# A change to a kernel

A Trainium2 kernel in raw Bass. Each change is traced through the code before it is run; then its result is given, and at the end why.

## The inputs

From the reference program:

~~~python
kernel_name = 'mk_gnn_preln_d4_gnn_r16_a962d7'
~~~

The reference program's inputs, by name, type and shape:

~~~text
x: float32 [6250, 128]
src: int32 [100000]
dst: int32 [100000]
edge_attr_3: float32 [100000, 3]
L0_gnn_W1: float32 [128, 128]
L0_gnn_b1: float32 [128]
L0_gnn_W2: float32 [128, 128]
L0_gnn_b2: float32 [128]
L2_gnn_W: float32 [128, 128]
L2_gnn_b: float32 [128]
L3_gnn_W1: float32 [131, 128]
L3_gnn_b1: float32 [128]
L3_gnn_W2: float32 [128, 128]
L3_gnn_b2: float32 [128]
L3_gnn_gamma: float32 [128]
L3_gnn_beta: float32 [128]
~~~

## The kernel

This version passes the check below. Parts that the changes do not touch are left out, as marked.

~~~python
import math
import concourse.bass as bass
from concourse import mybir
from contextlib import ExitStack
P = 128
N_NODES = 6250
N_EDGES = 100000
D_EDGE = 3
TILES = 4
CHUNK = TILES * P
CHUNKS = math.ceil(N_EDGES / CHUNK)
DST_ROW = CHUNK // 2
# ... lines 13 to 15 left out
NB = math.ceil(BLOCKS / GROUP) * GROUP
GROUPS = NB // GROUP
STEPS = CHUNKS + BLOCKS - 1
RING = 7
LAG = 3
PIECES = 4
PIECE = NB // PIECES
# ... lines 23 to 25 left out
LONG = 12
HOTS = 4
LOADED = 8
CAPS = 8
CAP_DIM = P // CAPS
# ... lines 31 to 37 left out
CONV1, CONV2, CAPS1, CAPS2, CAPS3, MEAN, EDGE = range(7)
PASSES = range(7)
GATHERS = (CONV1, CONV2, CAPS1, MEAN, EDGE)
SLOTS = {CONV1: FAR, CONV2: FAR, CAPS1: RING, CAPS2: RING, CAPS3: RING, MEAN: FAR, EDGE: FAR}
def uses_before(p, j, kind):
    return sum(CHUNKS // SLOTS[g] for g in kind if g < p and j < SLOTS[g])
def tiles_before(p, j):
    ends = sum((CHUNKS - 1) % SLOTS[g] == j for g in GATHERS if g < p)
    return uses_before(p, j, GATHERS) * TILES - ends * (TILES - LAST_TILES)
def build(nc, x_in, src_in, dst_in, dst_rows_in, row_last_in, last_row_in, last_col_in, attr_rows, w1, b1, w2, b2, w_mean, b_mean,
# ... lines 48 to 54 left out
    with ctx:
# ... lines 56 to 59 left out
        def sem(name):
            return ctx.enter_context(nc.semaphore(name))
        x = sb("x", [P, NB, P])
        h = sb("h", [P, NB, P])
        acc = sb("acc", [P, NB, P])
        u_parts = sb("u_parts", [P, NB, 3, P], bf16)
# ... lines 66 to 100 left out
        before = sb("before", [P, 2, 256])
# ... lines 102 to 139 left out
        share_p = [beside[:, 3 * P + i * TILES * CAPS:3 * P + (i + 1) * TILES * CAPS] for i in range(2)]
        caps_p = ps_c[:, 0:GROUP * CAPS]
# ... lines 142 to 149 left out
        tables = {p: nc.dram_tensor(f"table{p}", [NB * P, P], fp32, kind="Internal").ap() for p in GATHERS}
# ... lines 151 to 224 left out
        h_in = [sem(f"h_in{q}") for q in range(PIECES)]
# ... lines 226 to 230 left out
        root_out = sem("root_out")
        moments_ready = sem("moments_ready")
        blocks_normed = sem("blocks_normed")
        squared = sem("squared")
        caps_summed = sem("caps_summed")
# ... lines 236 to 241 stand in the diff
        x_flat, h_flat, acc_flat = (buf[:, :, :].rearrange("p b f -> p (b f)") for buf in (x, h, acc))
        sums_in = {CONV1: acc_flat, CONV2: h_flat, CAPS1: x_flat, CAPS2: x_flat, CAPS3: x_flat,
                   MEAN: acc_flat, EDGE: acc_flat}
        parts_flat = u_parts[:, :, :, :].rearrange("p b k f -> p (b k f)")
        WE_attr_flat = WE_attr[:, :, :].rearrange("k t f -> k (t f)")
        ENGINE = mybir.EngineType
# ... lines 248 to 262 left out
        class Step:
            def __init__(self, s0, k, at):
                self.s0, self.k, self.at = s0, k, at
                self.fixed = isinstance(s0, int)
# ... lines 267 to 270 left out
            def in_rounds(self, each, c):
                c += self.k // UNROLL * each
                if self.fixed:
# ... lines 274 to 289 left out
        def over_steps(eng, engine, body, lag, unroll=UNROLL, fixed=1, reach=None, ends=0, tables=True,
                       before=None, behind=None, tail=True):
            reach = lag if reach is None else reach
            window = UNROLL * max(1, math.ceil(reach / UNROLL))
            def values(s0, n):
                return chunks_of(engine, s0, n) if tables else None
            def one_tail(one, k, chunks, reach=window):
                s = steps_from(eng, STEPS, k + 1)[k]
                one(s, STEPS + k, lambda d, k=k: chunks[reach + k - d], lambda d, k=k: d > k)
            def rounds(s0, k0, n, back):
                left = max([one[1] for one in (before, behind) if one is not None], default=0)
                old = isinstance(s0, int) and s0 < left
                past = UNROLL * math.ceil(left / UNROLL)
                old_chunks = values(STEPS - past, past) if old else None
                chunks = values(s0 - back if back else s0, back + n)
                for k, s in enumerate(steps_from(eng, s0, n)):
                    if old and before is not None and s + 0 < before[1]:
                        one_tail(before[0], s + 0, old_chunks, past)
                    body(s, k0 + k, lambda d, k=k: chunks[back + k - d], lambda d, s=s: not s.fixed or s + 0 >= d)
                    if old and behind is not None and s + 0 < behind[1]:
                        one_tail(behind[0], s + 0, old_chunks, past)
            heads = next(n for n in range(max(fixed, window // UNROLL, math.ceil(lag / UNROLL)), STEPS)
                         if (STEPS - (n + ends) * UNROLL) % unroll == 0)
            for head in range(heads):
                rounds(head * UNROLL, head * UNROLL, UNROLL, min(head * UNROLL, window))
            with eng.Fori(0, (STEPS - (heads + ends) * UNROLL) // unroll) as g:
                rounds(g * unroll + heads * UNROLL, heads * UNROLL, unroll, window)
            for end in range(ends):
                s0 = STEPS - (ends - end) * UNROLL
                rounds(s0, s0, UNROLL, window)
            if lag and tail:
                chunks = values(STEPS - window, window)
                for k in range(lag):
                    one_tail(body, k, chunks)
        def on(k, age):
            return (k - age) % UNROLL == 0
        def blocks_at(eng, s, age, chunk):
            at = s.back(age)
            first = block_of(at, chunk(age))
            return ds(first if at.fixed else eng.snap(first), GROUP)
        def starts(s, age):
            return s.fixed and s + 0 == age
        assert GROUPS % 2 == 1 and UNROLL % HOTS == 0
        messages_at = [msg[:, i, :] for i in range(3)] + [before[:, :, :].rearrange("p g n -> p (g n)")]
        caps_cols = [ps_c[:, q * PIECE * CAPS:(q + 1) * PIECE * CAPS] for q in range(PIECES)]
        assert PIECES * PIECE * CAPS <= 512 and PIECES == 4
# ... lines 336 to 342 stand in the diff
                for n, a in ((1, CAPS1), (2, CAPS2), (3, CAPS3)):
                    for q in range(PIECES):
# ... lines 345 to 361 stand in the diff
                messages_at[buf].rearrange("p (c d) -> p c d", d=CAP_DIM),
                ring_flat[:, ds(ring_at(chunk), TILES * P)].rearrange("p (c d) -> p c d", d=CAP_DIM),
                shares.unsqueeze(2).to_broadcast([P, TILES * CAPS, CAP_DIM]), ALU.mult)
        hot_pairs = [hots[:, i, :, :] for i in range(HOTS)] + \
            [w[:, i, :, :].rearrange("p t f -> p (t f)").bitcast(bf16).rearrange("p (i n) -> p i n", i=2)
# ... lines 367 to 372 left out
        LOOP_FROM = PIECE_HEAD * UNROLL
        def hots_there(s, n):
            at = s + 0 if s.fixed else LOOP_FROM + s.k
            used = (n - 1) * (STEPS // LOADED + (at % LOADED >= STEPS % LOADED))
            count = 16 * (at // LOADED + 1 + used)
            return count if s.fixed else s.at((LOADED, count - 16 * LOOP_FROM // LOADED))
# ... lines 379 to 381 left out
        def piece(buf, q):
            return buf[:, q * PIECE:(q + 1) * PIECE]
        def group_block(buf, g, t):
            return buf[:, ds(g * GROUP, GROUP), :][:, t, :]
# ... lines 386 to 389 left out
        def near(b):
            half, at = divmod(b, NB // 2)
            place = acc[:, :, :].rearrange("p b f -> p (b f)") if half == 0 else \
                tmp.rearrange("p b f -> p (b f)")
            return place[:, at * DST_ROW:(at + 1) * DST_ROW].bitcast(i32)
        SPLIT_ORDER = sorted(((i, q) for i in range(3) for q in range(PIECES)),
                             key=lambda iq: (2 * iq[0] + iq[1], -iq[0]))
        PART_ORDER = [iq for iq in SPLIT_ORDER if iq[0] < 2]
# ... lines 398 to 407 left out
        def _(sp):
# ... lines 409 to 422 left out
            def load_attr(half, which):
                sp.dma_start(attr[:, half * RING * P:(half + 1) * RING * P],
                             attr_rows[ds(which, 1), :, :].rearrange("h k n -> (h k) n"))\
                  .then_inc(attr_in[half], 16)
            for half in range(FAR // RING):
                load_attr(half, half)
            sp.wait_ge(tabs_ready, 1)
            for p in PASSES:
                loads = p in (CAPS2, CAPS3)
                if p in (CONV1, MEAN):
                    source = acc if p == CONV1 else h
                    for i, (g0, g1) in enumerate(CUTS):
# ... lines 435 to 437 left out
                        elif g1 <= NORM_GROUPS:
# ... lines 439 to 443 left out
                if p == CAPS1:
                    sp.wait_ge(rows_stored, 16 * WINDOWS * 2)
                    for q in range(PIECES):
                        b0, b1 = q * PIECE, min((q + 1) * PIECE, BLOCKS)
# ... lines 448 to 467 left out
                def keys_of(c0, n):
                    return nc.values_load_multi_w_load_instructions(
                        key_row[0:1, ds(c0, n)], engines=[ENGINE.SP], min_val=0,
                        max_val=STEPS - 1, skip_runtime_bounds_check_because=BY_TABLE)[1]
                def far_round(q, first, last=False, p=p):
                    c0 = q * FAR
                    for half in range(2):
                        frees = not first or half
                        if frees:
                            keys = keys_of(c0 + (half - 1) * RING, RING)
                        if p == EDGE:
                            sp.wait_ge(attr_in[half], q * 16 + 16)
                            sp.sem_inc(attr_there, RING)
                        for j in range(RING):
                            publish(half * RING + j, q, last)
                            if frees:
                                free(keys[j], None, None)
                        if p == EDGE and frees and not (last and half):
                            load_attr(1 - half, q * 2 + (1 + half))
                def round_of(q, first, last=False, p=p, loads=loads):
# ... lines 488 to 490 left out
                    for j in range(RING):
# ... lines 492 to 494 left out
                        if loads:
# ... lines 496 to 499 left out
                            elif p == CAPS3 or j >= RING - LAG:
# ... lines 501 to 528 left out
            for g0, g1 in CUTS:
                sp.wait_ge(out_ready, g1)
                sp.dma_start(out.rearrange("p (b f) -> p b f", f=P)[:, g0 * GROUP:g1 * GROUP, :],
                             acc[:, g0 * GROUP:g1 * GROUP, :]).then_inc(stored, 16)
            sp.wait_ge(stored, 16 * len(CUTS))
        @block.gpsimd
        def _(pool):
# ... lines 536 to 559 left out
                      .then_inc(near_in[q], 16)
            pool.wait_ge(src_loaded, 16)
            def messages(m, past=None):
                G = STEPS * (CAPS1 + m)
                def body(s, k, chunk, have):
                    if have(0):
# ... lines 566 to 577 stand in the diff
                    nc.gpsimd.tensor_tensor(to, sums_out[k % len(sums_out)], to, ALU.add)\
                      .then_inc(step_added, 1)
                def make(s, k, chunk):
                    if k % 2 == 0:
                        at = k % HOTS
                        pool.wait_ge(exp_inverted, s + (G + 2))
                        pool.wait_ge(msg_ready, s + (G - 2))
                        nc.gpsimd.tensor_tensor(
                            prob_n[:, at:at + 2, :].rearrange("p i (t c) -> p (i t) c", c=CAPS),
                            prob[:, at:at + 2, :].rearrange("p i (t c) -> p (i t) c", c=CAPS),
                            psums[:, at:at + 2, :].rearrange("p i t -> p (i t)").unsqueeze(2)
                            .to_broadcast([P, 2 * TILES, CAPS]), ALU.mult).then_inc(share_ready, 2)
                    if m == 1 and s.fixed and s + 0 < 2:
                        pool.wait_ge(step_summed, s + (G - 1))
                    else:
# ... lines 593 to 599 stand in the diff
                slots = SLOTS[p]
                if before_this:
                    pool.wait_ge(slot_free, before_this)
                if p in (CONV1, MEAN):
                    pool.wait_ge(table_stored, 16 * len(CUTS) * (1 if p == CONV1 else 2))
# ... lines 605 to 616 left out
            for g in range(GROUPS):
                pool.wait_ge(out_scaled, g + 1)
                at = slice(g * GROUP, (g + 1) * GROUP)
                nc.gpsimd.tensor_tensor(acc[:, at, :], acc[:, at, :], h[:, at, :], ALU.add).then_inc(out_ready, 1)
        @block.tensor
        def _(pe):
# ... lines 623 to 670 left out
            def sum_step(s, k, p, rows, sums=ps_sum, read=step_added, hots_of=None):
                pe.wait_ge(hot_ready, s + (1 + STEPS * p))
                if not (s.fixed and s + STEPS * p < len(sums)):
                    pe.wait_ge(read, s + (STEPS * p + 1 - len(sums)))
                for t in range(TILES):
                    last = nc.tensor.matmul(sums[k % len(sums)][:, 0:P], lhsT=(onehot[:, k % HOTS, :, :] if hots_of is None else hots_of)[:, t, :],
                                            rhs=rows(t), start=(t == 0), stop=(t == TILES - 1))
                last.then_inc(step_summed, 1)
            def plain_pass(p, m, weights):
                product_age = 6 if p == MEAN else 5
                def body(s, k, chunk, have):
# ... lines 682 to 693 left out
                over_steps(pe, ENGINE.PE, body, 9 if p == MEAN else product_age, reach=0)
            def caps_pass(n, p, past=None):
                G = STEPS * p
                lag = SUM_LAG[p]
                back = 1 if p == CAPS1 else 0
# ... lines 699 to 706 stand in the diff
                                last = nc.tensor.transpose(ps_t[k % 2][:, t * P:(t + 1) * P],
                                                           hots[:, k % HOTS, 0, t * P:(t + 1) * P],
                                                           ident16[:, :])
                            last.then_inc(turned, 1)
                        else:
# ... lines 712 to 726 left out
                    if have(lag):
                        if p == CAPS2 and s.fixed and s + 0 < lag + 2:
# ... lines 729 to 735 left out
                over_steps(pe, ENGINE.PE, body, lag, LOADED, PIECE_HEAD if n else 1,
                           before=past if p == CAPS2 else None, behind=past if p == CAPS3 else None,
                           tail=p == CAPS3)
                return body, lag
            def edge_pass():
                G = STEPS * EDGE
                def body(s, k, chunk, have):
# ... lines 743 to 755 left out
                over_steps(pe, ENGINE.PE, body, 8, reach=2)
# ... lines 757 to 761 left out
            pe.wait_ge(part_out, len(PART_ORDER))
            pe.wait_ge(rest_out, len(PART_ORDER))
            past = caps_pass(0, CAPS1)
            past = caps_pass(1, CAPS2, past)
            caps_pass(2, CAPS3, past)
# ... lines 767 to 769 left out
        def _(act):
            roots = [0]
            def root(buf):
                roots[0] += 1
                act.wait_ge(root_in, roots[0])
                nc.scalar.activation(buf, buf, ACT.Sqrt).then_inc(root_out, 1)
            def copy_turned(s, m, age):
# ... lines 777 to 780 left out
                nc.scalar.activation(win_t.rearrange("p t f -> p (t f)"), ps_a[:, :], ACT.Copy)\
                  .then_inc(win_copied, UNROLL)
            def copy_rows(s, age):
# ... lines 784 to 787 left out
                nc.scalar.activation(row_t.rearrange("p t f -> p (t f)"), ps_c[:, :], ACT.Copy)\
# ... lines 789 to 805 left out
            def plain_pass(p, m):
                def rows_of(q, win):
                    return tables[q].rearrange("(b p) f -> p b f", p=P)[:, win, :]
                def body(s, k, chunk, have):
# ... lines 810 to 816 left out
                    if p != CONV1 and on(k, 9) and have(9):
# ... lines 818 to 823 left out
                        norm_window(s, m - 1, 9, (acc if p == CONV2 else h)[:, win, :], win, ACT.Relu)
                        if p == CONV2:
                            act.wait_ge(win_normed, s.back(9) + UNROLL)
                            nc.scalar.activation(win_sq.rearrange("p t f -> p (t f)"),
                                                 win_h.rearrange("p t f -> p (t f)"), ACT.Square)\
# ... lines 829 to 844 left out
                over_steps(act, ENGINE.Activation, body, {CONV1: 9, CONV2: 11, MEAN: 11}[p])
# ... lines 846 to 857 left out
                for t in range(GROUP):
                    last = nc.scalar.activation(group_block(to, g, t), group_block(source, g, t), func,
                                                bias=group_block(shift_cols, g, t),
                                                scale=group_block(rstd_cols, g, t))
                last.then_inc(blocks_normed, 1)
# ... lines 863 to 894 stand in the diff
                            if n:
                                act.wait_ge(caps_normed, PIECES * (n - 1) + q + 1)
                            else:
                                act.wait_ge(h_in[q], 16)
                        else:
                            act.wait_ge(rest_out, len(PART_ORDER) * n + PART_ORDER.index((i - 1, q)) + 1)
                        if i < 2:
                            nc.scalar.activation(piece(u_parts, q)[:, :, i, :],
                                                 piece(buf if i == 0 else x, q), ACT.Copy)\
                              .then_inc(part_out, 1)
                        else:
                            nc.scalar.activation(piece(x, q), piece(h, q), ACT.Copy)\
                              .then_inc(acc_started, 1)
# ... lines 908 to 926 left out
            def first_caps(s, k, chunk, have):
                G = STEPS * CAPS1
                if have(0):
                    if not (s.fixed and s + 0 < HOTS):
                        act.wait_ge(hots_saved[k % HOTS], s.in_rounds(16, 0))
                    act.wait_ge(hot_ready, s + (G + 1))
                    nc.scalar.activation(hots[:, k % HOTS, 0, :],
                                         first_hots[k % LOADED].rearrange("p t f -> p (t f)"),
                                         ACT.Copy).then_inc(hot16_ready, 1)
                if have(2):
                    save(s.back(2), k - 2)
                if have(1):
                    act.wait_ge(turned, s + G)
                    nc.scalar.activation(hots[:, (k - 1) % HOTS, 1, :], ps_t[(k - 1) % 2][:, :], ACT.Copy)\
# ... lines 941 to 945 left out
                if s.fixed and s + 0 < STEPS:
                    piece_work(s, CAPS1)
            def later_caps(n, p):
                G = STEPS * p
                def body(s, k, chunk, have):
                    if p == CAPS2 and s.fixed and s + 0 == 2:
# ... lines 952 to 956 left out
                    if have(1):
                        act.wait_ge(logit_ready, s + G)
                        if p == CAPS2 and s.fixed and s + 0 <= 2:
# ... lines 960 to 966 left out
                        nc.scalar.activation(onehot[:, (k - 1) % HOTS, :, :].rearrange("p t f -> p (t f)"),
                                             hot_pairs[hot_pair(n, k - 1)][:, 0, :], ACT.Copy)\
                          .then_inc(hot_ready, 1)
                        if not (s.fixed and s + (LOADED - 1) >= STEPS):
                            act.wait_ge(hot_ready, s + G)
                            load(s.back(1 - LOADED), n, k + LOADED - 1)
                        elif p == CAPS2:
# ... lines 974 to 976 left out
                    if have(4):
                        act.wait_ge(step_summed, s + (G - 3))
                        act.wait_ge(step_added, s + (G - 7))
                        nc.scalar.activation(sums_out[k % len(sums_out)], four_sums[k % len(four_sums)][:, 0:P],
                                             ACT.Copy).then_inc(sum_out, 1)
                    if s.fixed and s + 0 < STEPS:
                        piece_work(s, p)
                return body
            over_steps(act, ENGINE.Activation, first_caps, 2, LOADED, ends=8, tables=False, tail=False)
# ... lines 986 to 989 left out
            over_steps(act, ENGINE.Activation, second_caps, 4, LOADED, PIECE_HEAD, ends=8, tables=False,
                       before=(first_caps, 2), tail=False)
            over_steps(act, ENGINE.Activation, third_caps, 4, LOADED, PIECE_HEAD, ends=8, tables=False,
                       behind=(second_caps, 4))
            caps_root(3, 2)
            for i, (b0, b1) in enumerate(MOMENT_PARTS):
                if i == 2:
                    caps_root(3, 3)
                    norm_groups(x, h, ACT.Relu, 6, NORM_GROUPS)
                root(small[:, 2, b0:b1])
                norms[0] += 1
# ... lines 1001 to 1008 stand in the diff
            norm_groups(h, x, ACT.Relu, 0, GROUPS)
            act.sem_inc(attr_t_ready, STEPS * EDGE)
            act.sem_inc(msg_ready, STEPS)
            G = STEPS * EDGE
            def body(s, k, chunk, have):
                if have(0):
# ... lines 1015 to 1017 left out
                    nc.scalar.activation(attr_t[0:TILES * D_EDGE, k % 2, :],
                                         attr[:, ds((chunk(0) % FAR) * P, P)], ACT.Copy)\
# ... lines 1020 to 1031 left out
            over_steps(act, ENGINE.Activation, body, 11)
            norm_rows(x, acc, groups=0)
            for g in SCALAR_NORMS:
                act.wait_ge(y_in[g // 4], 16)
                norm_group(x, acc, ACT.Identity, g)
        @block.vector
        def _(dve):
            links = [0]
            V = nc.vector
            def link(ins):
                links[0] += 1
                ins.then_inc(chain, 1)
                dve.wait_ge(chain, links[0])
            def each_group(body, first=0):
                with dve.Fori(first, GROUPS) as g:
                    for t in range(GROUP):
                        last = body(g, t)
# ... lines 1049 to 1059 left out
            def moments(buf, g, t):
                return V.bn_stats(group_block(stats, g, t), group_block(buf, g, t))
            norms = [0]
            def layernorm(b0, b1):
                mean_e, var_e, mean_o, var_o = (stats[:, b0:b1, i] for i in (1, 2, 4, 5))
                total, diff, var, rstd, shift = (small[:, i, b0:b1] for i in range(5))
                V.tensor_tensor(total, mean_e, mean_o, ALU.add)
                link(V.tensor_tensor(diff, mean_e, mean_o, ALU.subtract))
                V.tensor_tensor(var, var_e, var_o, ALU.add)
                link(V.tensor_tensor(rstd, diff, diff, ALU.mult))
                link(V.scalar_tensor_tensor(out=diff, in0=rstd, scalar=P / 4.0, in1=var, op0=ALU.mult,
                                            op1=ALU.add))
                V.tensor_scalar(var, diff, 1.0 / P, LN_EPS, ALU.mult, ALU.add).then_inc(root_in, 1)
                root()
                link(V.reciprocal(rstd, var))
# ... lines 1075 to 1087 left out
            def biased(s, m, age, bias):
                product = product_of(s, m, age)
                V.tensor_tensor(product, product, per_feature(bias, GROUP), ALU.add)\
# ... lines 1091 to 1093 left out
            def window_moments(s, m, n, age, rows):
# ... lines 1095 to 1104 left out
                V.tensor_tensor(diff, mean_e, mean_o, ALU.subtract)
                V.tensor_tensor(total, mean_e, mean_o, ALU.add)
                V.tensor_tensor(var, var_e, var_o, ALU.add).then_inc(win_spread, UNROLL)
# ... lines 1108 to 1110 left out
                V.scalar_tensor_tensor(out=diff, in0=square, scalar=P / 4.0, in1=var, op0=ALU.mult,
                                       op1=ALU.add).then_inc(win_mixed, UNROLL)
                dve.wait_ge(win_mixed, done)
                V.tensor_scalar(var, diff, 1.0 / P, LN_EPS, ALU.mult, ALU.add).then_inc(win_var, UNROLL)
# ... lines 1115 to 1122 left out
            def rows(buf, win):
                return per_row(buf[:, win], [P, GROUP, P])
            def hot(s, k, chunk, p):
                row0 = s + 0
                buffers = first_hots if p == CAPS1 else first_hots[0:HOTS]
                if p == CAPS1 and s.fixed and s + 0 < LOADED:
# ... lines 1129 to 1131 left out
                V.scalar_tensor_tensor(out=buffers[k % len(buffers)],
# ... lines 1133 to 1135 left out
                                       op0=ALU.add, op1=ALU.is_equal).then_inc(hot_ready, 1)
# ... lines 1137 to 1147 left out
            def plain_pass(p, window, lag):
                ahead = len(plain_sums) - 1
                def body(s, k, chunk, have):
# ... lines 1151 to 1160 left out
            link(V.tensor_copy(row_last, row_last_i))
            for q in range(GROUPS):
                for b in range(q * GROUP, (q + 1) * GROUP):
                    at = b % PIECE * DST_ROWS
                    last = V.tensor_scalar(less_rows[:, at:at + DST_ROWS], row_last, node_id[:, b:b + 1],
                                           0.0, ALU.is_lt, ALU.add, accum_out=found[:, b:b + 1])
                link(last)
# ... lines 1168 to 1172 left out
            link(V.tensor_scalar(tmp_col[:, :], last_col[:, :], 7, None, ALU.logical_shift_right))
            V.tensor_scalar(low_row[:, :], tmp_row[:, :], float(BLOCKS - 1), None, ALU.min)
            link(V.tensor_scalar(low_col[:, :], tmp_col[:, :], float(BLOCKS - 1), None, ALU.min))
            V.tensor_tensor(key_row[:, :], low_row[:, :], iota[0:1, 0:CHUNKS], ALU.add)
            link(V.tensor_tensor(key_col[:, :], low_col[:, :], iota_c[:, :], ALU.add))
# ... lines 1178 to 1182 left out
            V.scalar_tensor_tensor(out=minus_block[:, :], in0=iota[:, :], scalar=-1.0, in1=ps_a[:, 0:256],
                                   op0=ALU.mult, op1=ALU.add)
            link(V.tensor_scalar(small[:, 6, 0:1], iota[:, 0:1], 1.0, None, ALU.mult))
# ... lines 1186 to 1190 left out
            def nearest(q):
                dve.wait_ge(near_in[q], 16 * GROUP)
                for b in range(q * GROUP, (q + 1) * GROUP):
                    at = b % PIECE * DST_ROW
                    last = V.tensor_scalar(less[:, at:at + DST_ROW], near(b), node_id[:, b:b + 1], 0.0,
                                           ALU.is_lt, ALU.add, accum_out=below[:, b:b + 1])
                link(last)
            def degrees(i, known):
                b0, b1 = DEG_PARTS[i]
                cols = slice(b0 + i, known)
                V.scalar_tensor_tensor(out=first_edge[:, cols], in0=found[:, cols], scalar=float(DST_ROW),
                                       in1=below[:, cols], op0=ALU.mult, op1=ALU.add).then_inc(first_ready, 1)
                part = slice(b0, b1)
                dve.wait_ge(next_first, i + 1)
                link(V.tensor_tensor(deg[:, part], ps_b[:, part], first_edge[:, part], ALU.subtract))
                link(V.tensor_scalar(deg[:, part], deg[:, part], 0.0, None, ALU.max))
                V.tensor_scalar(small[:, 5, part], deg[:, part], 1.0, None, ALU.add).then_inc(root_in, 1)
                V.tensor_scalar(no_edge[:, part], deg[:, part], 0.0, None, ALU.is_equal)
                link(V.tensor_scalar(small[:, 6, part], deg[:, part], 1.0, None, ALU.max))
                V.reciprocal(rdeg[:, part], small[:, 6, part])
            def scaled_rows(i):
                part = slice(*DEG_PARTS[i])
                root()
                link(V.reciprocal(dinv[:, part], small[:, 5, part]))
                for g0, g1 in CUTS[2 * i:2 * i + 2]:
                    cut = slice(g0 * GROUP, g1 * GROUP)
                    dve.wait_ge(blocks_normed, g1)
                    V.tensor_tensor(acc[:, cut, :], h[:, cut, :],
# ... lines 1219 to 1230 left out
            def conv1_window(s, k, chunk, have):
                if on(k, 6) and have(6):
                    win = blocks_at(dve, s, 6, chunk)
                    read_window(s, 0, CONV1, 6,
                                lambda into: V.tensor_tensor(into, acc[:, win, :], rows(dinv_p, win), ALU.mult))
# ... lines 1236 to 1245 left out
            link(V.tensor_copy(iota_p, iota[:, 0:P]))
# ... lines 1247 to 1249 left out
            def conv2_window(s, k, chunk, have):
# ... lines 1251 to 1254 left out
                if on(k, 9) and have(9):
                    win = blocks_at(dve, s, 9, chunk)
                    product = biased(s, 1, 9, B2)
                    V.tensor_tensor(acc[:, win, :], x[:, win, :], product, ALU.add).then_inc(win_out, UNROLL)
                    window_moments(s, 1, 0, 9, acc[:, win, :])
                if on(k, 10) and have(10):
                    window_scales(s, 0, 10, blocks_at(dve, s, 10, chunk))
                if on(k, 11) and have(11):
                    dve.wait_ge(win_squares, s.back(11) + UNROLL)
                    V.tensor_reduce(caps_p,
                                    win_sq.rearrange("p t (c d) -> p (t c) d", d=CAP_DIM), AX, ALU.add)\
                     .then_inc(win_caps_sum, UNROLL)
                if on(k, 12) and have(12):
                    done = s.back(12) + UNROLL
                    cols = caps_p
                    caps = win_h.rearrange("p t (c d) -> p (t c) d", d=CAP_DIM)
                    dve.wait_ge(win_caps_root, done)
                    V.tensor_scalar(cols, cols, 1e-12, None, ALU.max).then_inc(win_caps_max, UNROLL)
                    dve.wait_ge(win_caps_max, done)
                    V.reciprocal(cols, cols).then_inc(win_caps_inv, UNROLL)
                    dve.wait_ge(win_caps_inv, done)
                    V.tensor_tensor(caps, caps, per_row(cols, [P, GROUP * CAPS, CAP_DIM]), ALU.mult)\
# ... lines 1277 to 1283 stand in the diff
                dve.wait_ge(caps_rooted, PIECES * (n - 1) + q + 1)
# ... lines 1285 to 1326 stand in the diff
                    if i == 0:
                        to, rest = piece(x, q), piece(source, q)
                    else:
                        dve.wait_ge(rest_out, len(PART_ORDER) * n + PART_ORDER.index((0, q)) + 1)
                        to, rest = piece(u_parts, q)[:, :, 2, :], piece(x, q)
                    V.tensor_tensor(to, rest, piece(u_parts, q)[:, :, i, :], ALU.subtract)\
                     .then_inc(rest_out, 1)
            def caps_pass(n, p, past=None):
# ... lines 1335 to 1338 left out
                def body(s, k, chunk, have):
                    one, two = (k - near) % 2, (k - far) % 2
                    def sum_exps():
                        dve.wait_ge(prob_ready, s + (G + 1 - far))
                        V.tensor_reduce(psums[:, two, :],
                                        prob[:, two, :].rearrange("p (t c) -> p t c", c=CAPS), AX, ALU.add)\
# ... lines 1345 to 1348 left out
                    def share():
                        dve.wait_ge(exp_inverted, s + (G + 1 - far))
                        V.tensor_tensor(share_p[two].rearrange("p (t c) -> p t c", c=CAPS),
                                        prob[:, two, :].rearrange("p (t c) -> p t c", c=CAPS),
                                        per_row(psums[:, two, :], [P, TILES, CAPS]), ALU.mult)\
                         .then_inc(share_ready, 1)
                    def sum_pair():
                        at = (k - 3) % HOTS
                        dve.wait_ge(prob_ready, s + (G - 1))
                        if p == CAPS2 and s.fixed and s + 0 == 3:
# ... lines 1359 to 1361 left out
                        V.tensor_reduce(psums[:, at:at + 2, :],
                                        prob[:, at:at + 2, :].rearrange("p i (t c) -> p i t c", c=CAPS),
                                        AX, ALU.add).then_inc(exp_summed, 2)
# ... lines 1365 to 1373 left out
                    if have(near):
                        place = ring_at(chunk(near))
                        if not s.fixed:
# ... lines 1377 to 1386 left out
                    if have(near):
# ... lines 1388 to 1390 left out
                        V.tensor_reduce(logit[:, one, :],
                                        zu[:, one, :].rearrange("p (c d) -> p c d", d=CAP_DIM), AX, ALU.add)\
# ... lines 1393 to 1402 left out
                    if s.fixed and s + 0 < STEPS:
                        piece_work(s, p)
                over_steps(dve, ENGINE.DVE, body, lag, LOADED if p == CAPS1 else LONG, PIECE_HEAD - 1 if n else 1,
                           ends=PIECE_TAIL, before=past, tail=p == CAPS3)
                return body, lag
            for done in (zu_ready, logit_ready, msg_ready, share_ready, exp_summed, exp_inverted):
                dve.sem_inc(done, STEPS * CAPS1)
            make_parts(0, h)
            dve.wait_ge(acc_started, PIECES)
            past = caps_pass(0, CAPS1)
            past = caps_pass(1, CAPS2, past)
# ... lines 1414 to 1428 stand in the diff
            for b in range(NORM_GROUPS * GROUP, NB):
                last = V.tensor_scalar(h[:, b, :], x[:, b, :], small[:, 3, b:b + 1], small[:, 4, b:b + 1],
                                       ALU.mult, ALU.add)
            link(last)
            own = h[:, NORM_GROUPS * GROUP:, :]
# ... lines 1434 to 1436 left out
            link(V.tensor_tensor(acc[:, :, :], h[:, :, :], per_row(no_edge_p, [P, NB, P]), ALU.mult))
            dve.wait_ge(table_stored, 32 * len(CUTS))
            def mean_window(s, k, chunk, have):
                if on(k, 6) and have(6):
                    win = blocks_at(dve, s, 6, chunk)
                    read_window(s, 2, MEAN, 6,
                                lambda into: V.tensor_tensor(into, acc[:, win, :], rows(rdeg_p, win), ALU.mult))
                if on(k, 9) and have(9):
# ... lines 1445 to 1447 left out
                    V.scalar_tensor_tensor(out=h[:, win, :], in0=product, scalar=0.0, in1=x[:, win, :],
                                           op0=ALU.max, op1=ALU.add).then_inc(win_out, UNROLL)
# ... lines 1450 to 1452 left out
                if on(k, 12) and have(12):
# ... lines 1454 to 1456 left out
                    V.tensor_tensor(win_rows, ps_b[:, :].rearrange("p (t f) -> p t f", f=P),
                                    per_feature(BE, GROUP), ALU.add).then_inc(win_rows_ready, UNROLL)
            plain_pass(MEAN, mean_window, 12)
            V.memset(acc[:, :, :], 0.0).then_inc(acc_started, 1)
# ... lines 1461 to 1463 left out
            link(V.tensor_copy(bt_p, BT[:, :]))
            for b in range(NB):
                last = V.scalar_tensor_tensor(out=x[:, b, :], in0=bo_p, scalar=deg[:, b:b + 1],
                                              in1=x[:, b, :], op0=ALU.mult, op1=ALU.add)
            link(last)
            link(V.tensor_tensor(h[:, :, :], h[:, :, :], bt_p.unsqueeze(1).to_broadcast([P, NB, P]),
                                 ALU.add))
            dve.sem_inc(pre_ready, STEPS * EDGE)
            G = STEPS * EDGE
            def edge_body(s, k, chunk, have):
# ... lines 1474 to 1476 left out
                if have(1):
# ... lines 1478 to 1481 left out
                    V.tensor_tensor(zu[:, one, :], ps_u[one][:, :],
                                    ring_of(EDGE)[:, ds(ring_at(chunk(1), EDGE), TILES * P)], ALU.add)\
# ... lines 1484 to 1486 left out
                if on(k, 6) and have(6):
                    win = blocks_at(dve, s, 6, chunk)
                    read_window(s, 3, EDGE, 6,
                                lambda into: V.tensor_tensor(
                                    into, acc[:, win, :], one_p.unsqueeze(2).to_broadcast([P, GROUP, P]),
                                    ALU.mult))
                if on(k, 10) and have(10):
                    win = blocks_at(dve, s, 10, chunk)
                    dve.wait_ge(rows_stored, s.back(10).in_rounds(16, 16 * WINDOWS * 3))
                    V.tensor_tensor(win_y, x[:, win, :], product_of(s, 3, 10), ALU.add)\
# ... lines 1497 to 1503 left out
            over_steps(dve, ENGINE.DVE, edge_body, 10)
# ... lines 1505 to 1508 left out
            for g in range(GROUPS):
                if g in VECTOR_NORMS:
                    dve.wait_ge(y_in[g // 4], 16)
                    for t in range(GROUP):
                        b = g * GROUP + t
                        last = V.tensor_scalar(acc[:, b, :], x[:, b, :], small[:, 3, b:b + 1],
                                               small[:, 4, b:b + 1], ALU.mult, ALU.add)
                    link(last)
                else:
                    dve.wait_ge(blocks_normed, NORMED[3] + SCALAR_NORMS.index(g) + 1)
                at = slice(g * GROUP, (g + 1) * GROUP)
                V.tensor_tensor(acc[:, at, :], acc[:, at, :],
# ... lines 1521 to 1561 left out
~~~

## The check

Each version is built for the chip and then run in the instruction-level simulator with its race detector on. The run must end, and the outputs must be finite and agree with the reference within bounds. A version can fail by a data race, a semaphore race, a deadlock, NaN or inf, wrong values, a read of memory that it has not written, or a refusal by the build. The simulator fills memory that was never written with NaN and refuses most reads of bytes that still belong to an earlier tile.

## Change 1, to the kernel above

~~~diff
--- before.py
+++ after.py
@@ -236,6 +236,7 @@
         caps_rooted = sem("caps_rooted")
         caps_normed = sem("caps_normed")
         rest_out = sem("rest_out")
+        last_rest_out = sem("last_rest_out")
         part_out = sem("part_out")
         acc_started = sem("acc_started")
         ring_flat = ring[:, :, :].rearrange("p j n -> p (j n)")
@@ -336,7 +337,9 @@
         MOMENT_PARTS = [(0, 2 * PIECE), (2 * PIECE, 3 * PIECE), (3 * PIECE, NB)]
         def whole_at(q):
             return min(CHUNKS - 1 + (q + 1) * PIECE, STEPS)
-        HALVES = (slice(0, (PIECE + 1) // 2), slice((PIECE + 1) // 2, PIECE))
+        THIRDS = [slice((PIECE * i + 2) // 3, (PIECE * (i + 1) + 2) // 3) for i in range(3)]
+        SECOND_RESTS = {1: (12, 16, 17), 2: (11, 13, 15), 3: ()}
+        SUMS_AT = {1: (13, 17, 18), 2: (15, 17, 19), 3: ()}
         PIECE_HEAD, PIECE_TAIL = 11, 9
         def piece_at(s, p, d):
             if s.fixed:
@@ -345,17 +348,19 @@
                         if (p - a) * STEPS + (s + 0) == CHUNKS + 7 + (q + 1) * PIECE + d:
                             return n, q
             return None
-        def half(buf, q, i):
-            return piece(buf, q)[:, HALVES[i]]
+        def third(buf, q, i):
+            return piece(buf, q)[:, THIRDS[i]]
         def scratch(q, i):
             at = q * PIECE * (3 * P // 2)
-            h0 = HALVES[i].start * P
+            h0 = THIRDS[i].start * P
             return u_parts[:, :, :, :].rearrange("p b k f -> p (b k f)").bitcast(fp32)[
-                :, at + h0:at + HALVES[i].stop * P].rearrange("p (b f) -> p b f", f=P)
+                :, at + h0:at + THIRDS[i].stop * P].rearrange("p (b f) -> p b f", f=P)
         def cols_of(q, i):
-            return caps_cols[q][:, HALVES[i].start * CAPS:HALVES[i].stop * CAPS]
-        def halves_before(n, q):
-            return 2 * (PIECES * (n - 1) + q)
+            return caps_cols[q][:, THIRDS[i].start * CAPS:THIRDS[i].stop * CAPS]
+        def thirds_before(n, q):
+            return 3 * (PIECES * (n - 1) + q)
+        def rests_before(n, q):
+            return 2 * thirds_before(n, q) if n == 1 else 2 * thirds_before(n, 0) + 3 * q
         sums_out = [m[:, 0:P] for m in (next_row, next_block)] + [iota[:, 0:P], iota[:, P:2 * P]]
         def message(eng, buf, chunk, shares):
             return eng.tensor_tensor(
@@ -566,12 +571,21 @@
                         make(s, k, chunk)
                     if have(3):
                         add(s.back(3), k - 3, chunk(3))
+                    for i in range(3):
+                        at = piece_at(s, CAPS1 + m, SECOND_RESTS[2][i])
+                        if s.fixed and s + 0 < STEPS and at is not None and at[0] == 2:
+                            rest_of_second(*at, i)
+                def rest_of_second(n, q, i):
+                    pool.wait_ge(part_out, len(PART_ORDER) + 2 * thirds_before(n, q) + 3 + i + 1)
+                    nc.gpsimd.tensor_tensor(third(u_parts, q, i)[:, :, 2, :], third(x, q, i),
+                                            third(u_parts, q, i)[:, :, 1, :], ALU.subtract)\
+                      .then_inc(last_rest_out, 1)
                 def add(s, k, chunk):
                     place = block_of(s, chunk) * P
                     if not s.fixed:
                         place = pool.snap(place)
                     if s.fixed and (s + 0) % PIECE == 0 and s + 0 < PIECES * PIECE:
-                        pool.wait_ge(acc_started, PIECES + halves_before(m, (s + 0) // PIECE + 1))
+                        pool.wait_ge(acc_started, PIECES + thirds_before(m, (s + 0) // PIECE + 1))
                     pool.wait_ge(step_added, s + G)
                     pool.wait_ge(sum_out, s + (G + 1))
                     to = x_flat[:, ds(place, P)]
@@ -593,7 +607,8 @@
                         pool.wait_ge(step_summed, s + (G + 1 - len(messages_at)))
                     pool.wait_ge(share_ready, s + (G + 1))
                     message(nc.gpsimd, k % len(messages_at), chunk(0), prob_n[:, k % HOTS, :]).then_inc(msg_ready, 1)
-                over_steps(pool, ENGINE.Pool, body, 3, LONG, PIECE_HEAD, behind=past, tail=m == 2)
+                over_steps(pool, ENGINE.Pool, body, 3, LONG, PIECE_HEAD, ends=5 if m == 1 else 0, behind=past,
+                           tail=m == 2)
                 return body, 3
             for n, p in enumerate(GATHERS):
                 before_this = CHUNKS * p
@@ -699,8 +714,10 @@
                 def body(s, k, chunk, have):
                     if have(0):
                         if n and s.fixed and (s + 0) % PIECE == 0 and s + 0 < PIECES * PIECE:
-                            pe.wait_ge(part_out, len(PART_ORDER) + 2 * halves_before(n, (s + 0) // PIECE + 1))
-                            pe.wait_ge(rest_out, len(PART_ORDER) + 2 * halves_before(n, (s + 0) // PIECE + 1))
+                            pe.wait_ge(part_out, len(PART_ORDER) + 2 * thirds_before(n, (s + 0) // PIECE + 1))
+                            pe.wait_ge(rest_out, len(PART_ORDER) + rests_before(n, (s + 0) // PIECE + 1))
+                            if n == 2:
+                                pe.wait_ge(last_rest_out, 3 * ((s + 0) // PIECE + 1))
                         if p == CAPS1:
                             pe.wait_ge(hot16_ready, s + (G + 1))
                             for t in range(TILES):
@@ -863,32 +880,39 @@
             rstd_cols, shift_cols = (small[:, i, :].unsqueeze(2) for i in (3, 4))
             def squares(n, q, i):
                 act.wait_ge(step_added, STEPS * (CAPS1 + n - 1) + whole_at(q))
-                nc.scalar.activation(scratch(q, i), half(x, q, i), ACT.Square).then_inc(squared, 1)
+                nc.scalar.activation(scratch(q, i), third(x, q, i), ACT.Square).then_inc(squared, 1)
             def caps_root(n, q):
-                act.wait_ge(caps_summed, halves_before(n, q) + 2)
+                act.wait_ge(caps_summed, thirds_before(n, q) + 3)
                 nc.scalar.activation(caps_cols[q], caps_cols[q], ACT.Sqrt).then_inc(caps_rooted, 1)
             def first_part(n, q, i):
-                act.wait_ge(caps_normed, halves_before(n, q) + i + 1)
-                nc.scalar.activation(half(u_parts, q, i)[:, :, 0, :], half(x, q, i), ACT.Copy).then_inc(part_out, 1)
+                act.wait_ge(caps_normed, thirds_before(n, q) + i + 1)
+                nc.scalar.activation(third(u_parts, q, i)[:, :, 0, :], third(x, q, i), ACT.Copy).then_inc(part_out, 1)
             def second_part(n, q, i):
-                act.wait_ge(rest_out, len(PART_ORDER) + 2 * halves_before(n, q) + i + 1)
-                nc.scalar.activation(half(u_parts, q, i)[:, :, 1, :], half(x, q, i), ACT.Copy).then_inc(part_out, 1)
+                act.wait_ge(rest_out, len(PART_ORDER) + rests_before(n, q) + i + 1)
+                nc.scalar.activation(third(u_parts, q, i)[:, :, 1, :], third(x, q, i), ACT.Copy).then_inc(part_out, 1)
             def start_sums(n, q, i):
-                act.wait_ge(rest_out, len(PART_ORDER) + 2 * halves_before(n, q) + 2 + i + 1)
-                nc.scalar.activation(half(x, q, i), half(h, q, i), ACT.Copy).then_inc(acc_started, 1)
+                if n == 1:
+                    act.wait_ge(rest_out, len(PART_ORDER) + rests_before(n, q) + 3 + i + 1)
+                else:
+                    act.wait_ge(last_rest_out, 3 * q + i + 1)
+                nc.scalar.activation(third(x, q, i), third(h, q, i), ACT.Copy).then_inc(acc_started, 1)
             def piece_work(s, p):
-                for i in range(2):
+                for i in range(3):
                     at = piece_at(s, p, i - 4)
                     if at is not None:
                         squares(*at, i)
-                    if piece_at(s, p, 6 + i) is not None and piece_at(s, p, 6 + i)[0] < 3:
-                        first_part(*piece_at(s, p, 6 + i), i)
-                    if piece_at(s, p, 9 + i) is not None and piece_at(s, p, 9 + i)[0] < 3:
-                        second_part(*piece_at(s, p, 9 + i), i)
-                    if piece_at(s, p, 12 + i) is not None and piece_at(s, p, 12 + i)[0] < 3:
-                        start_sums(*piece_at(s, p, 12 + i), i)
-                if piece_at(s, p, 2) is not None:
-                    caps_root(*piece_at(s, p, 2))
+                    at = piece_at(s, p, 7 + i)
+                    if at is not None and at[0] < 3:
+                        first_part(*at, i)
+                    at = piece_at(s, p, 10 + i)
+                    if at is not None and at[0] < 3:
+                        second_part(*at, i)
+                    for n in (1, 2):
+                        at = piece_at(s, p, SUMS_AT[n][i])
+                        if at is not None and at[0] == n:
+                            start_sums(*at, i)
+                if piece_at(s, p, 3) is not None:
+                    caps_root(*piece_at(s, p, 3))
             def split(n, buf):
                     for i, q in SPLIT_ORDER:
                         if i == 0:
@@ -1001,8 +1025,8 @@
                 act.wait_ge(moments_ready, norms[0])
                 if i == 0:
                     norm_groups(x, h, ACT.Relu, 0, 4)
-                    squares(3, 3, 0)
-                    squares(3, 3, 1)
+                    for third_of in range(3):
+                        squares(3, 3, third_of)
                 elif i == 1:
                     norm_groups(x, h, ACT.Relu, 4, 6)
             plain_pass(MEAN, 2)
@@ -1277,7 +1301,7 @@
                      .then_inc(win_rows_ready, UNROLL)
             plain_pass(CONV2, conv2_window, 12)
             def sum_squares(n, q, i):
-                dve.wait_ge(squared, halves_before(n, q) + i + 1)
+                dve.wait_ge(squared, thirds_before(n, q) + i + 1)
                 V.tensor_reduce(cols_of(q, i), scratch(q, i).rearrange("p b (c d) -> p (b c) d", d=CAP_DIM),
                                 AX, ALU.add).then_inc(caps_summed, 1)
             def invert_norms(n, q):
@@ -1285,42 +1309,43 @@
                 link(V.tensor_scalar(caps_cols[q], caps_cols[q], 1e-12, None, ALU.max))
                 link(V.reciprocal(caps_cols[q], caps_cols[q]))
             def divide(n, q, i):
-                caps = half(x, q, i).rearrange("p b (c d) -> p (b c) d", d=CAP_DIM)
+                caps = third(x, q, i).rearrange("p b (c d) -> p (b c) d", d=CAP_DIM)
                 V.tensor_tensor(caps, caps, per_row(cols_of(q, i), list(caps.shape)), ALU.mult)\
                  .then_inc(caps_normed, 1)
             def rest_of_first(n, q, i):
-                dve.wait_ge(part_out, len(PART_ORDER) + 2 * halves_before(n, q) + i + 1)
-                V.tensor_tensor(half(x, q, i), half(x, q, i), half(u_parts, q, i)[:, :, 0, :], ALU.subtract)\
+                dve.wait_ge(part_out, len(PART_ORDER) + 2 * thirds_before(n, q) + i + 1)
+                V.tensor_tensor(third(x, q, i), third(x, q, i), third(u_parts, q, i)[:, :, 0, :], ALU.subtract)\
                  .then_inc(rest_out, 1)
             def rest_of_second(n, q, i):
-                dve.wait_ge(part_out, len(PART_ORDER) + 2 * halves_before(n, q) + 2 + i + 1)
-                V.tensor_tensor(half(u_parts, q, i)[:, :, 2, :], half(x, q, i), half(u_parts, q, i)[:, :, 1, :],
+                dve.wait_ge(part_out, len(PART_ORDER) + 2 * thirds_before(n, q) + 3 + i + 1)
+                V.tensor_tensor(third(u_parts, q, i)[:, :, 2, :], third(x, q, i), third(u_parts, q, i)[:, :, 1, :],
                                 ALU.subtract).then_inc(rest_out, 1)
             def residual(n, q, i):
-                dve.wait_ge(caps_normed, halves_before(n, q) + i + 1)
-                link(V.tensor_tensor(half(x, q, i), half(x, q, i), half(acc, q, i), ALU.add))
+                dve.wait_ge(caps_normed, thirds_before(n, q) + i + 1)
+                link(V.tensor_tensor(third(x, q, i), third(x, q, i), third(acc, q, i), ALU.add))
             def piece_moments(q, i):
-                for b in range(q * PIECE + HALVES[i].start, q * PIECE + HALVES[i].stop):
+                for b in range(q * PIECE + THIRDS[i].start, q * PIECE + THIRDS[i].stop):
                     last = V.bn_stats(stats[:, b, :], x[:, b, :])
                 link(last)
             def piece_work(s, p):
-                for i in range(2):
+                if piece_at(s, p, 5) is not None:
+                    invert_norms(*piece_at(s, p, 5))
+                for i in range(3):
                     if piece_at(s, p, i) is not None:
                         sum_squares(*piece_at(s, p, i), i)
-                    if piece_at(s, p, 5 + i) is not None:
-                        divide(*piece_at(s, p, 5 + i), i)
-                    at = piece_at(s, p, 8 + i)
+                    if piece_at(s, p, 6 + i) is not None:
+                        divide(*piece_at(s, p, 6 + i), i)
+                    at = piece_at(s, p, 9 + i)
                     if at is not None and at[0] < 3:
                         rest_of_first(*at, i)
                     elif at is not None:
                         residual(*at, i)
-                    at = piece_at(s, p, 11 + i)
-                    if at is not None and at[0] < 3:
+                    at = piece_at(s, p, SECOND_RESTS[1][i])
+                    if at is not None and at[0] == 1:
                         rest_of_second(*at, i)
-                    elif at is not None:
+                    at = piece_at(s, p, 12 + i)
+                    if at is not None and at[0] == 3:
                         piece_moments(at[1], i)
-                if piece_at(s, p, 4) is not None:
-                    invert_norms(*piece_at(s, p, 4))
             def make_parts(n, source):
                 for i, q in PART_ORDER:
                     dve.wait_ge(part_out, len(PART_ORDER) * n + PART_ORDER.index((i, q)) + 1)
@@ -1414,15 +1439,15 @@
             caps_pass(2, CAPS3, past)
             layernorm(*MOMENT_PARTS[0])
             for q in range(2, PIECES):
-                for i in range(2):
-                    if q > 2:
+                for i in range(3):
+                    if q > 2 or i > 1:
                         sum_squares(3, q, i)
                 invert_norms(3, q)
-                for i in range(2):
+                for i in range(3):
                     divide(3, q, i)
-                for i in range(2):
+                for i in range(3):
                     residual(3, q, i)
-                for i in range(2):
+                for i in range(3):
                     piece_moments(q, i)
                 layernorm(*MOMENT_PARTS[q - 1])
             dve.wait_ge(moments_ready, norms[0])
~~~

### Trace

1. The diff, hunk by hunk.
- A new semaphore `last_rest_out`.
- `HALVES` becomes `THIRDS`. `SECOND_RESTS` and `SUMS_AT` are added.
- `third`, `scratch` and `cols_of` index x, h, acc, u_parts and the caps columns in `ps_c`; `thirds_before` and `rests_before` give counts for the waits.
- Pool gains `rest_of_second` for n=2, and its `acc_started` target changes.
- Pool pass m=1 gets `ends=5`.
- PE waits are recounted and a `last_rest_out` wait is added.
- ACT helpers and `piece_work` use three slices with new offsets, and `caps_root` moves from 2 to 3.
- ACT after the passes issues three `squares(3, 3, ...)`.
- DVE helpers and `piece_work` are recut, and `invert_norms` moves from 4 to 5.
- The DVE epilogue has thirds and the condition `if q > 2 or i > 1`.

2. Constants. CHUNKS = ceil(100000/512) = 196. BLOCKS is not printed; 6250 nodes over 128 give 49. The 512-column PSUM views split as `(t f)` with f = 128 give GROUP 4, so NB = 52, GROUPS = 13 (odd, as asserted), PIECE = 13 and STEPS = 244. THIRDS are 0:5, 5:9, 9:13, covering all 13 blocks. `piece_at` matches at 203 + 13(q+1) + d: 216+d, 229+d, 242+d, 255+d for q = 0 to 3, with 244 subtracted when it falls in the next pass.

3. Does scratch get overwritten before it is summed? In fp32 columns of a piece the scratch thirds are 0:640, 640:1152 and 1152:1664, while `first_part(.., 0)` writes within 0:960. It waits `caps_normed`, which follows `invert_norms`, `caps_rooted` and `caps_summed` at `thirds_before + 3`. All three sums have read scratch by then, so this closes.

4. Semaphore numbering. `part_out` gets three first and three second parts per piece at d = 7, 8, 9, 10, 11, 12; the next piece starts at 20. `rest_out` for n=1 is incremented at 9, 10, 11, 12, 16, 17, six per piece, next piece from 22. For n=2 it gets three per piece, and `rests_before(2, q)` = 24 + 3q agrees. PE for n=2, q=0 waits `rest_out` 8 + 27, `part_out` 8 + 30 and `last_rest_out` 3; all match the producers.

5. The new Pool instruction. It reads x and u_parts part 1 and writes u_parts part 2, all SBUF, which GpSimd may access. Its `part_out` wait is on `second_part`, which itself waited for `rest_of_first`, so x is settled. `start_sums` for n=2 overwrites x only after `last_rest_out` at 3q + i + 1. PE reads part 2 after its own wait. The data order holds.

6. Are all Pool trips in fixed code? For m=1, 61 - (heads + 5) must divide by 3, and heads = 11 works: steps 0 to 43 fixed, 15 loop trips, then 224 to 243 fixed. Rest work for n=2 is at 227, 229, 231, 240, 242, then 0, 9, 11, 13, 22, 24, 26 of the next pass. The old heads covered 52 steps; the last start wait is for add step 39, made at step 42, which is still under 44. No trip is lost.

7. Could Pool and ACT block each other in the n=2 work? Pool d = 11, 13, 15 needs ACT parts of 10, 11, 12. ACT starts sums at 15, 17, 19 on Pool's 11, 13, 15. ACT's ordinary `have(4)` work already needs the message that Pool made four steps back, and Pool's `add(s.back(3))` needs `sum_out` from ACT step d+1. No cycle is seen there.

8. The `acc_started` target for m=1 starts at 4 + 3 = 7, where it was 4 + 2 = 6. ACT's three `start_sums` for n=1, q=0 supply the 3. The initial fill is held by `dve.wait_ge(acc_started, PIECES)` before DVE's first pass, on which the shares depend.

9. The end of CAPS3. For n=3, q=2, ACT issues squares at 238, 239 and 240, inside the pass. `caps_root` at 242 + 3 = 245 falls outside, and the code calls `caps_root(3, 2)` directly after the pass. DVE's sums fall at 242, 243 and 244. The guard `if s.fixed and s + 0 < STEPS` admits 242 and 243 and excludes 244. So `sum_squares(3, 2, 2)` is not issued in the pass; the epilogue condition `q > 2 or i > 1` supplies it.

10. Where does that epilogue stand in DVE's program? The order is `layernorm(*MOMENT_PARTS[0])`, then the q=2 loop with `sum_squares(3, 2, 2)`, `invert_norms`, and so on. `layernorm` increments `root_in`, calls `root()`, then takes `V.reciprocal(rstd, var)` of the rooted var. The body of DVE's `root` is left out, but var is rooted in place by ACT, whose `root` ends in `.then_inc(root_out, 1)`; the call is the place for the wait on it.

11. ACT's order at the same point is `third_caps` pass, `caps_root(3, 2)`, then the loop over MOMENT_PARTS, whose i=0 trip calls `root(small[:, 2, b0:b1])`. `caps_root(3, 2)` waits `caps_summed` for `thirds_before(3, 2) + 3` = 3(4·2 + 2) + 3 = 33. The sums issued before DVE's layernorm are 24 for n=1 and n=2, 6 for n=3 q=0 and q=1, and 2 for q=2: 32 in all.

12. Can another instruction supply the 33rd increment? Only `sum_squares` increments `caps_summed` in the printed code, and its next call is behind the layernorm on DVE. The VectorE queue is strict FIFO by the Trainium skill's page on TensorE, and a sequencer wait holds what follows. ACT's root for the layernorm is likewise behind its own wait. In the halves version both q=2 sums were at 242 and 243, so the target was met inside the pass; the third slice moved one sum past the boundary.

13. Remaining epilogue. Moments for q=1 end at 229 + 14 = 243, inside the pass, so the first layernorm's statistics are complete. The three final squares for q=3 match their sums. These do not affect the block.

14. Forecast: ACT waits for `caps_summed` 33 while DVE waits for ACT's square root, with the 33rd sum behind that wait. This cycle is met on every schedule; no earlier race was found. A deadlock is expected at the end of CAPS3.

Verdict before the run: it deadlocks (chance of passing: 4 in 100).

### Result

The version deadlocked.

~~~text
DeadlockException: Deadlock detected!
simulate(): machine quiescent with 16 timeline(s) still parked — deadlock:
  core 0 I-14852: parked on SemWait { wait: SyncWait { sync_type: semaphore, id: 128, ant_name: Some("table_stored"), wait_mode: sem_ge_imm, wait_value: Some(128), wait_reg: None }, receive_overhead_ns: 8 }
  core 0 I-1840: parked on SemWait { wait: SyncWait { sync_type: semaphore, id: 232, ant_name: Some("blocks_normed"), wait_mode: sem_ge_imm, wait_value: Some(17), wait_reg: None }, receive_overhead_ns: 0 }
  core 0 I-26756: parked on SemWait { wait: SyncWait { sync_type: semaphore, id: 158, ant_name: Some("landed"), wait_mode: sem_ge_reg, wait_value: None, wait_reg: Some("PE_tmp_26752") }, receive_overhead_ns: 12 }
  core 0 I-31465: parked on SemWait { wait: SyncWait { sync_type: semaphore, id: 234, ant_name: Some("caps_summed"), wait_mode: sem_ge_imm, wait_value: Some(33), wait_reg: None }, receive_overhead_ns: 8 }
  core 0 I-42262: parked on SemWait { wait: SyncWait { sync_type: semaphore, id: 230, ant_name: Some("root_out"), wait_mode: sem_ge_imm, wait_value: Some(4), wait_reg: None }, receive_overhead_ns: 7 }
[cut]
~~~

## Trying a fix

Steps 9 to 12 found it: the `caps_summed` 33 line is `caps_root(3, 2)`, and the `root_out` 4 line is DVE's wait inside `layernorm(*MOMENT_PARTS[0])`. The message is cut after that. The repair must issue `sum_squares(3, 2, 2)` before that layernorm.

~~~diff
--- before.py
+++ after.py
@@ -1438,8 +1438,9 @@
             past = caps_pass(1, CAPS2, past)
             caps_pass(2, CAPS3, past)
+            sum_squares(3, 2, 2)
             layernorm(*MOMENT_PARTS[0])
             for q in range(2, PIECES):
                 for i in range(3):
-                    if q > 2 or i > 1:
+                    if q > 2:
                         sum_squares(3, q, i)
                 invert_norms(3, q)
~~~

The moved sum waits for `squared` 33, which ACT supplies at step 240, before `caps_root(3, 2)`. It raises `caps_summed` to 33, so ACT reaches the layernorm's root. The later `caps_rooted` 11, `squared` 34 to 36 and `caps_summed` 36 still match. No instruction is added or lost. The remaining risk is a race or a wrong value in the recut work that the deadlock hid; none is seen in the printed lines. Chance of passing: 88 in 100.

The patched version passed the check.

The run confirms that the earlier sum ends the deadlock and that no later fault shows in the check; the patched version was not run on a chip. The patch cures the fault: it keeps the thirds and issues the sum once, ahead of the reply it has to enable. Reading the `root_out` line as DVE's wait rests on the left-out body of `root`, though the parked wait fits it. The sentence that the repair must issue the sum before the layernorm is too strict: by the printed order, `caps_root(3, 2)` moved on ACT to after that layernorm's `root` would break the cycle too, because DVE would then reach the sum. That version was not run.

## Why change 1 failed

An engine that runs in program order must issue each increment that another engine's wait needs from it before it waits for a reply that the other engine issues behind that wait. The rule follows from the in-order issue of ACT and DVE. Before the change, the halves left no sum of that piece for the epilogue, so the layernorm stood behind all of them.

A chip would likely hang too (not run): the kernel's own semaphores form the cycle, and the Trainium skill's debugging page names unsatisfiable waits as a cause of hangs.

The trace in hindsight. The forecast was right, and steps 9 to 12 decided it; they hold. Step 10 rested on the left-out body of DVE's `root`; the parked wait on `root_out` supports its reading. Step 2 inferred BLOCKS and GROUP, and step 6 took UNROLL as 4 without a printed line; the 33 in the message follows from the printed `PIECES` and the three slices, and tests none of these. The patched version leaves the code of steps 3 to 8 as it was, so its pass settles those data-order and coverage doubts for the simulator. It settles nothing about them on a chip.

To carry over. When work in a software pipeline is cut into more slices, find which slices fall past the last step. Then place each one in its engine's epilogue against every wait that the other engine issues before its next reply.
